# A change to a kernel

A Trainium2 kernel in raw Bass. Each change is traced through the code before it is run; then its result is given, and at the end why.

## The inputs

From the reference program:

~~~python
kernel_name = 'mk_xattn_seq_d2_seqx_r4_ddf4c1'
~~~

The reference program's inputs, by name, type and shape:

~~~text
x: float32 [4, 512, 256]
ctx_768: float32 [4, 1601, 192]
L0_xattn_Wq1: float32 [256, 1024]
L0_xattn_Wk1: float32 [256, 1024]
L0_xattn_Wv1: float32 [256, 1024]
L0_xattn_Wo1: float32 [1024, 256]
L0_xattn_bo1: float32 [256]
L0_xattn_Wq2: float32 [256, 1024]
L0_xattn_Wk2: float32 [192, 1024]
L0_xattn_Wv2: float32 [192, 1024]
L0_xattn_Wo2: float32 [1024, 256]
L0_xattn_bo2: float32 [256]
L0_xattn_Wp: float32 [256, 2048]
L0_xattn_bp: float32 [2048]
L0_xattn_Wf: float32 [1024, 256]
L0_xattn_bf: float32 [256]
L0_xattn_g1: float32 [256]
L0_xattn_b1: float32 [256]
L0_xattn_g2: float32 [256]
L0_xattn_b2: float32 [256]
L0_xattn_g3: float32 [256]
L0_xattn_b3: float32 [256]
L1_xattn_sq_w: float32 [256, 256]
L1_xattn_sk_w: float32 [256, 256]
L1_xattn_sv_w: float32 [256, 256]
L1_xattn_so_w: float32 [256, 256]
L1_xattn_so_b: float32 [256]
L1_xattn_cq_w: float32 [256, 256]
L1_xattn_ck_w: float32 [192, 256]
L1_xattn_cv_w: float32 [192, 256]
L1_xattn_co_w: float32 [256, 256]
L1_xattn_co_b: float32 [256]
L1_xattn_n1_g: float32 [256]
L1_xattn_n1_b: float32 [256]
L1_xattn_n2_g: float32 [256]
L1_xattn_n2_b: float32 [256]
L1_xattn_n3_g: float32 [256]
L1_xattn_n3_b: float32 [256]
L1_xattn_n4_g: float32 [256]
L1_xattn_n4_b: float32 [256]
L1_xattn_f1_w1: float32 [256, 1024]
L1_xattn_f1_b1: float32 [1024]
L1_xattn_f1_w2: float32 [1024, 256]
L1_xattn_f1_b2: float32 [256]
L1_xattn_f2_w1: float32 [256, 1024]
L1_xattn_f2_b1: float32 [1024]
L1_xattn_f2_w2: float32 [1024, 256]
L1_xattn_f2_b2: float32 [256]
~~~

## The kernel

This version passes the check below. Parts that the changes do not touch are left out, as marked.

~~~python
from contextlib import ExitStack
import concourse.bass as bass
from concourse import mybir
F32 = mybir.dt.float32
F32R = mybir.dt.float32r
ALU = mybir.AluOpType
ACT = mybir.ActivationFunctionType
AX = mybir.AxisListType
P = 128
B = 4
NQ = 512
DIM = 256
KT = DIM // P
# ... lines 14 to 22 left out
BANK = 512
class Attention:
    def __init__(self, name, layer, keys, cross):
        self.name, self.layer, self.keys, self.cross = name, layer, keys, cross
# ... lines 27 to 31 left out
        self.NG = B * self.groups_b
        self.kp = keys + keys % 2
        self.NC = -(-keys // P)
        self.NCP = -(-self.NC // 2)
        self.U = self.NCP * self.G
        self.scale = self.dh ** -0.5
        self.NB = -(-keys // BANK)
        self.blk = keys if self.NB == 1 else 402
        self.block_at = [0] if self.NB == 1 else [0, 400, 800, keys - 402]
        self.rows = self.inner // self.groups_b
# ... lines 42 to 45 left out
SELF0 = Attention("self0", 0, NQ, False)
CROSS0 = Attention("cross0", 0, SC, True)
SELF1 = Attention("self1", 1, NQ, False)
# ... lines 49 to 62 left out
class Program:
    def __init__(self, nc, ins, out, keep):
# ... lines 65 to 68 left out
        self.x = dram("x_scratch", [B, P, KT, NQ], F32)
        self.q, self.k, self.v, self.o = {}, {}, {}, {}
        for a in (SELF0, CROSS0, SELF1, CROSS1):
            self.q[a.name] = [dram(f"q_{p}_{a.name}", [a.NG, a.rows, NQ], F32) for p in ("hi", "lo")]
            self.k[a.name] = [dram(f"k_{p}_{a.name}", [a.NG, a.rows, a.kp], F32) for p in ("hi", "lo")]
            self.v[a.name] = dram(f"v_{a.name}", [a.NG, P, a.NC, P], F32)
            self.o[a.name] = [dram(f"o_{p}_{a.name}", [a.NG, P, NQ], F32) for p in ("hi", "lo")]
        self.maxima = [dram(f"maxima{n}", [32, P], F32) for n in range(2)]
        self.inverse = [dram(f"inverse{n}", [32, P], F32) for n in range(2)]
        self.vec = self.sbuf("vectors", [P, NVEC], F32)
        self.ones = self.sbuf("ones", [P, P], F32)
# ... lines 80 to 82 left out
    def sbuf(self, name, shape, dt):
        return self.keep.enter_context(self.nc.sbuf_tensor(name, shape, dt))
    def sem(self, name):
        handle = self.phase_sems.enter_context(self.nc.semaphore(name))
        self.handles.append(handle)
        return handle
# ... lines 89 to 96 left out
        at = VEC_AT[name] + t
        return self.vec[:, at:at + 1]
def setup_phase(pr):
# ... lines 100 to 102 left out
    with ExitStack() as st:
# ... lines 104 to 109 left out
        def _(pool):
            nc.gpsimd.memset(pr.ones[:], 1.0)
# ... lines 112 to 120 left out
def project_phase(pr, name, after=None, ff=None, attn=None, x_in=None, x_out=None):
# ... lines 122 to 126 left out
    cross = a is not None and a.cross
    qt = a.inner // P if attn else 0
    kcols = ([(0, NQ)] if not cross else [(0, 402), (402, 400), (802, 400), (1202, 400)]) if attn else []
    vhalf = a.inner // min(a.inner, BANK) if attn else 0
    vw = a.inner // vhalf if attn else 0
    NV = a.NC if attn else 0
    AHEAD = {("mean", 0), ("var", 0), ("scale", 0), ("shift", 0), ("after", 0), ("after", 1), ("residual", 0)}
    prologue = [("after", 0), ("after", 1), ("residual", 0)] * bool(after)
    prologue += [("mean", 0), ("var", 0), ("scale", 0), ("shift", 0)]
    qs = [("q", m) for m in range(qt)]
    ks = [("k", m) for m in range(qt * len(kcols))]
    vs = [("v", ch) for ch in range(NV)]
    kvs = sorted(ks + vs, key=lambda step: (step[1] + 0.5) / len(ks if step[0] == "k" else vs))
# ... lines 140 to 151 stand in the diff
        order = ([("swap_x", 0)] + qs[:4] + [("context", 0)] + qs[4:] + [("after", 0), ("after", 1),
                 ("residual", 0)] + kvs[:2] + [("mean", 0)] + kvs[2:5] + [("var", 0)] + kvs[5:8] + [("scale", 0)]
                 + kvs[8:10] + [("shift", 0)] + kvs[10:])
    elif attn:
        order = ([("swap_x", 0)] + qs[:4] + [("mean", 0)] + qs[4:6] + [("var", 0)] + qs[6:] + kvs[:5]
                 + [("scale", 0)] + kvs[5:] + [("shift", 0)])
    else:
        order = gates + [("after", 0)] + outs + [("swap_x", 0), ("after", 1), ("residual", 0), ("mean", 0),
                                                 ("var", 0), ("scale", 0), ("shift", 0)]
    last_order = [s for s in order if s not in AHEAD]
    def d_tiles(kind):
        return {"mean": 1, "var": 1, "q": 1, "k": 1, "out": 1, "gate": int(geglu)}.get(kind, 0)
# ... lines 164 to 166 left out
    ND, NA = sum(d_tiles(k) for k, _ in order), sum(a_tiles(k) for k, _ in order)
    GR = 2 if geglu else 3
    NAB = 2 if after else 4
    NSPLIT = qt * (1 + len(kcols))
    SPL = 4
    VPL = 4 if cross and ff else 2
    uses = [len(range(s, NSPLIT, SPL)) for s in range(SPL)]
    v_uses = [len(range(s, NV, VPL)) for s in range(VPL)]
    split_no = {step: n for n, step in enumerate(s for s in order if s[0] in "qk")}
# ... lines 176 to 179 left out
    def sem(what):
        return pr.sem(f"{name}_{what}")
# ... lines 182 to 187 left out
    HALVES = [slice(0, NQ // 2), slice(NQ // 2, NQ)]
    centred = sem("centred")
    squared, inverted, rooted, scaled = sem("squared"), sem("inverted"), sem("rooted"), sem("scaled")
# ... lines 191 to 195 left out
    with ExitStack() as st:
        def sb(what, shape, dt=F32):
            return st.enter_context(nc.sbuf_tensor(f"{name}_{what}", shape, dt))
# ... lines 199 to 203 left out
        if after:
            ko = after[0].groups_b
            wo = weight(after[1], P, ko, DIM)
# ... lines 207 to 213 left out
        x = sb("x", [P, KT, NQ])
        x_from = sb("x_from", [P, KT, NQ]) if after else x
        xc, sq = sb("xc", [P, KT, NQ]), sb("sq", [P, KT, NQ])
        ud = sq if ff and attn else sb("ud", [P, KT, NQ])
        var, dev = sb("var", [P, NQ]), sb("dev", [P, NQ])
        z = [[sb(f"z{ln}_{h}", [P, KT, NQ], F32R) for h in ("hi", "lo")] for ln in range(n_ln)]
        ln_vectors = [x_[1:3] for x_ in (ff, attn) if x_]
        if after:
            o = [sb(f"o_{h}", [P, ko, NQ], F32R) for h in ("hi", "lo")]
        if ff:
            u = [sb(f"u_{h}", [P, FT, NQ], F32R) for h in ("hi", "lo")]
            gate = sb("gate", [P, GR, NQ])
            uf = sb("uf", [P, 2, NQ]) if geglu else gate
        if attn:
            sp_hi, sp_lo = sb("split_hi", [P, SPL, NQ], F32R), sb("split_lo", [P, SPL, NQ], F32R)
            v_sb = sb("v_sb", [P, VPL, a.groups_b * P])
            if cross:
                ctx_raw = sb("ctx_raw", [P, 2, SCP])
                c = [sb(f"c_{h}", [P, 2, SCP], F32R) for h in ("hi", "lo")]
        ps = st.enter_context(nc.psum_tensor(f"{name}_ps", [P, 8, BANK], F32))
        pieces, split_by = [], {}
        for which, hi, lo, p, t, n in weights:
            src = pr.ins[which].rearrange("(t p) n -> p t n", p=p)
            for_context = cross and which in attn[4:6]
# ... lines 238 to 257 left out
        def product3(out, w, wsl, y, ysl, kts):
            n = 0
            for kt in range(kts):
                for wi, yi in ((0, 0), (0, 1), (1, 0)):
                    last = nc.tensor.matmul(out, w[wi][(slice(None), kt) + wsl], y[yi][(slice(None), kt) + ysl],
                                            start=(n == 0), stop=(n == 3 * kts - 1))
                    n += 1
            return last
        def product5(out, x_, xsl, y, ysl):
# ... lines 267 to 270 left out
            for n, (p_, r_) in enumerate(pairs):
                last = nc.tensor.matmul(out, p_[:, xsl], r_[:, ysl], start=(n == 0), stop=(n == 4))
            return last
# ... lines 274 to 279 left out
        def _(sp):
            def load_x(b):
                sp.dma_start(x_from[:], x_in[bass.ds(b, 1)].rearrange("b p t n -> (b p) t n")).then_inc(x_loaded, 16)
            def load_o(b):
                for h in range(2):
                    sp.dma_start(words(o[h][:]), pr.o[after[0].name][h][bass.ds(b * ko, ko)]
# ... lines 286 to 298 left out
            def element(b, steps, more):
                d = ac = 0
                if after and more:
                    sp.wait_ge(r_read, KT * (b + 1))
                    load_x(b + 1)
                for kind, m in steps:
                    if kind == "swap_x":
# ... lines 306 to 312 left out
                    elif (kind, m) == ("after", 1) and more > 1:
                        sp.wait_ge(r_tile, KT * (b + 2))
                        load_o(b + 2)
                    elif kind == "context":
# ... lines 317 to 319 left out
                    elif kind == "q":
                        store_split(b, (kind, m), d, pr.q[a.name], m, 0, NQ)
# ... lines 322 to 335 left out
            for i, piece in enumerate(pieces):
# ... lines 337 to 339 left out
                if after and i + 1 == min(NR, split_by[after[1]]):
                    load_o(0)
            if cross:
                load_context(0)
            if after:
                sp.wait_ge(r_tile, KT)
                load_o(1)
            with sp.Fori(0, B - 2, 1) as b:
                element(b, order, 2)
            element(B - 2, order, 1)
# ... lines 350 to 367 left out
        def _(pe):
            def element(b, steps):
# ... lines 370 to 378 left out
                def statistic(src):
                    out = d_bank()
                    for kt in range(KT):
                        last = nc.tensor.matmul(out, pr.mean_ones[:], src[:, kt, :],
                                                start=(kt == 0), stop=(kt == KT - 1))
                    last.then_inc(d_tile, 1)
                for kind, m in steps:
                    of = nxt if m == 0 else b
                    if kind == "after":
                        if m == 0:
                            pe.wait_ge(w_split, split_by[after[1]])
# ... lines 390 to 394 left out
                    elif kind == "mean":
                        if m:
                            pe.wait_ge(d_read, 1 + d_count(b, d))
                        elif after:
# ... lines 399 to 402 left out
                    elif kind == "var":
# ... lines 404 to 419 left out
                    elif kind in ("q", "k", "v"):
                        pe.wait_ge(w_split, len(pieces))
                        if kind == "q" or not cross:
# ... lines 423 to 429 left out
                        elif kind == "k":
                            t, c0, w = k_place(m)
                            rows, cols, out = slice(t * P, (t + 1) * P), slice(c0, c0 + w), d_bank()[:, 0:w]
                            if cross:
                                last = product5(out, wk, rows, c, cols)
                            else:
                                last = product3(out, wk, (rows,), src, (cols,), KT)
                            last.then_inc(d_tile, 1)
                        else:
                            r = a.chunk_rows(m)
                            for hf in range(vhalf):
                                rows, cols = slice(m * P, m * P + r), slice(hf * vw, (hf + 1) * vw)
                                out = a_bank()[0:r, 0:vw]
                                if cross:
                                    last = product5(out, c, rows, wv, cols)
                                else:
                                    last = product3(out, src, (rows,), wv, (cols,), KT)
                                last.then_inc(a_tile, 1)
# ... lines 448 to 452 left out
            with pe.Fori(0, B - 1, 1) as b:
                element(b, order)
            element(B - 1, last_order)
        @block.scalar
        def _(act):
            def element(b, steps):
# ... lines 459 to 466 left out
                for kind, m in steps:
                    of = nxt if m == 0 else b
                    if kind == "mean":
# ... lines 470 to 472 left out
                    elif kind == "scale":
                        for n, half in enumerate(HALVES):
                            act.wait_ge(inverted, 2 * ln_no(m, of) + n + 1)
                            nc.scalar.activation(dev[:, half], var[:, half], ACT.Sqrt).then_inc(rooted, 1)
                    elif kind == "shift":
# ... lines 478 to 480 left out
                        for n, half in enumerate(HALVES):
                            act.wait_ge(scaled, 2 * ln_no(m, of) + n + 1)
                            for kt in range(KT):
                                last = nc.scalar.activation(z[m][0][:, kt, half], ud[:, kt, half], ACT.Identity,
                                                            bias=pr.vcol(ln_vectors[m][1], kt))
                            last.then_inc(z_hi_done, 1)
# ... lines 487 to 498 left out
                    elif kind == "context":
                        act.wait_ge(ctx_loaded, 16 * (b + 1))
                        nc.scalar.copy(c[0][:], ctx_raw[:]).then_inc(ctx_hi_done, 1)
                    elif kind in ("q", "k"):
                        n, w = split_no[kind, m], NQ if kind == "q" else k_place(m)[2]
# ... lines 504 to 528 left out
            with act.Fori(0, B - 1, 1) as b:
                element(b, order)
            element(B - 1, last_order)
        @block.vector
        def _(dve):
            def element(b, steps):
# ... lines 535 to 543 left out
                for kind, m in steps:
                    of = nxt if m == 0 else b
                    if kind == "residual":
# ... lines 547 to 549 left out
                        for t in range(KT):
                            dve.wait_ge(r_tile, KT * nxt + t + 1)
                            nc.vector.scalar_tensor_tensor(out=x[:, t, :], in0=ps[:, 6 + t, :],
                                                           scalar=pr.vcol(after[2], t), in1=x_from[:, t, :],
                                                           op0=ALU.add, op1=ALU.add).then_inc(r_read, 1)
                    elif kind == "mean":
                        mean = tile_here()
                        for half in HALVES:
                            for kt in range(KT):
                                last = nc.vector.tensor_tensor(xc[:, kt, half], x[:, kt, half], mean[:, half],
                                                               ALU.subtract)
                            last.then_inc(centred, 1)
                        dve.wait_ge(centred, 2 * ln_no(m, of) + 2)
                        dve.sem_inc(d_read, 1)
                    elif kind == "var":
                        nc.vector.tensor_scalar(var[:], tile_here(), EPS, None, ALU.add).then_inc(d_read, 1)
                        dve.wait_ge(d_read, 1 + d_count(b, d) + 1)
                        for half in HALVES:
                            nc.vector.reciprocal(var[:, half], var[:, half]).then_inc(inverted, 1)
                    elif kind == "scale":
                        for n, half in enumerate(HALVES):
                            dve.wait_ge(rooted, 2 * ln_no(m, of) + n + 1)
                            for kt in range(KT):
                                last = nc.vector.scalar_tensor_tensor(
                                    out=ud[:, kt, half], in0=xc[:, kt, half],
                                    scalar=pr.vcol(ln_vectors[m][0], kt), in1=dev[:, half],
                                    op0=ALU.mult, op1=ALU.mult)
                            last.then_inc(scaled, 1)
                    elif kind == "shift":
                        for n, half in enumerate(HALVES):
                            dve.wait_ge(z_hi_done, 2 * ln_no(m, of) + n + 1)
                            for kt in range(KT):
                                last = nc.vector.scalar_tensor_tensor(
                                    out=z[m][1][:, kt, half], in0=ud[:, kt, half],
                                    scalar=pr.vcol(ln_vectors[m][1], kt), in1=z[m][0][:, kt, half].bitcast(F32),
                                    op0=ALU.add, op1=ALU.subtract)
                        last.then_inc(z_done, 1)
                    elif kind == "gate":
                        if geglu:
# ... lines 589 to 591 left out
                            nc.vector.scalar_tensor_tensor(
                                out=uf[:, m % GR, :], in0=t, scalar=pr.vcol(ff[4], m), in1=gate[:, m % GR, :],
                                op0=ALU.add, op1=ALU.mult).then_inc(d_read, 1)
# ... lines 595 to 598 left out
                    elif kind == "context":
# ... lines 600 to 602 left out
                    elif kind == "out":
                        nc.vector.scalar_tensor_tensor(out=x[:, m, :], in0=tile_here(), scalar=pr.vcol(ff[6], m),
                                                       in1=x[:, m, :], op0=ALU.add, op1=ALU.add)\
                            .then_inc(d_read, 1)
                    elif kind in ("q", "k"):
                        n, w = split_no[kind, m], NQ if kind == "q" else k_place(m)[2]
# ... lines 609 to 626 left out
            with dve.Fori(0, B - 1, 1) as b:
                element(b, order)
            element(B - 1, last_order)
def attend_narrow(pr, name, a):
    nc = pr.nc
    pr.start_phase()
    NC, KP, S, NB, NG = a.NC, a.kp, a.keys, a.NB, a.NG
    SLOTS = 3 if a.cross else 4
# ... lines 635 to 638 left out
    MXB, SCB = 4, 3
    LEAD = 4 if a.cross else 5
    OS = 3
    T = NG * NC
    HALF = NQ // 2
    LAST = a.chunk_rows(NC - 1)
    NV = 1 + (LAST < P)
    BACK = 1 if a.cross else 2
    INVERT_AT = NC + 4 if a.cross else 2 * NC
    HIGH_AT = NC + 10 if a.cross else 3 * NC
    def pairs_by(tau):
        return min(NG * PAIRS, -(-PAIRS * (NC + LEAD + tau + 1) // NC))
    def sem(what):
        return pr.sem(f"{name}_{what}")
    loaded = [sem(f"loaded{s}") for s in range(SLOTS)]
    v_loaded = [sem(f"v_loaded{s}") for s in range(SLOTS)]
    fill_set, minus_set, filled, pad_set = sem("fill_set"), sem("minus_set"), sem("filled"), sem("pad_set")
    item_done, item_read, max_done, turned = sem("item_done"), sem("item_read"), sem("max_done"), sem("turned")
    max_stored, row_loaded = ([sem(f"{what}{n}") for n in range(2)] for what in ("max_stored", "row_loaded"))
    st_done, exp_done, pv_done, pv_copied = sem("st_done"), sem("exp_done"), sem("pv_done"), sem("pv_copied")
    den_loaded, inv_loaded = ([sem(f"{what}{s}") for s in range(OS)] for what in ("den_loaded", "inv_loaded"))
    inverted, inv_stored, divided = sem("inverted"), sem("inv_stored"), sem("divided")
    o_hi_done, o_lo_done = sem("o_hi_done"), sem("o_lo_done")
    o_stored = [sem(f"o_stored{s}") for s in range(OS)]
    with ExitStack() as st:
        def sb(what, shape, dt=F32):
            return st.enter_context(nc.sbuf_tensor(f"{name}_{what}", shape, dt))
        kst = [sb(f"k_stack{s}", [P, 2, KP], F32R) for s in range(SLOTS)]
        qst = [sb(f"q_stack{s}", [P, 2, NQ], F32R) for s in range(SLOTS)]
        v = [sb(f"v{s}", [P, NC, P]) for s in range(SLOTS)]
        prob = sb("prob", [P, RC, 4, BANK])
# ... lines 670 to 672 left out
        o_full = sb("o_full", [P, OS, NQ])
        den, inv = sb("den", [P, OS, 16]), sb("inv", [P, OS, NQ])
        o_hi, o_lo = sb("o_hi", [P, OS, NQ], F32R), sb("o_lo", [P, OS, NQ], F32R)
        mx = st.enter_context(nc.psum_tensor(f"{name}_mx", [P, MXB, BANK], F32))
        sc = st.enter_context(nc.psum_tensor(f"{name}_sc", [P, SCB, BANK], F32))
        pv = st.enter_context(nc.psum_tensor(f"{name}_pv", [P, BANK], F32))
# ... lines 679 to 686 left out
        def _(sp):
# ... lines 688 to 703 left out
            def store_maxima(n):
# ... lines 705 to 707 left out
                sp.dma_start(pr.maxima[n % 2].rearrange("c (b i) -> b c i", b=4), row_turned[:, n % 2, :])\
                    .then_inc(max_stored[n % 2], 16)
            def load_maxima(n):
                sp.wait_ge(max_stored[n % 2], 16 * (n // 2 + 1))
                sp.dma_start(words(qst[n % SLOTS][63:P:64]),
                             pr.maxima[n % 2][0:16].rearrange("(r j t) i -> r j (t i)", r=2, j=2))\
                    .then_inc(row_loaded[n % 2], 16)
            def load_sums(n):
                sp.wait_ge(pv_copied, n + 1)
                sp.dma_start(den[:, n % OS, :], o_full[16:P:32, n % OS, :].rearrange("h (x i) -> h x i", x=32))\
                    .then_inc(den_loaded[n % OS], 16)
            def store_inverses(n):
                sp.wait_ge(inverted, n + 1)
                if n >= 2:
                    sp.wait_ge(inv_loaded[(n - 2) % OS], 16 * ((n - 2) // OS + 1))
                sp.dma_start(pr.inverse[n % 2][0:16].rearrange("c (y i) -> (c y) i", i=16), den[:, n % OS, :])\
                    .then_inc(inv_stored, 16)
            def load_inverses(n):
                sp.wait_ge(inv_stored, 16 * (n + 1))
                if n >= OS:
                    sp.wait_ge(divided, n - OS + 1)
                rows = pr.inverse[n % 2][0:16].rearrange("(h u c) i -> h u (c i)", h=4, u=1)
                sp.dma_start(inv[:, n % OS, :], rows.to_broadcast([4, 32, NQ])).then_inc(inv_loaded[n % OS], 16)
            def store(n):
# ... lines 732 to 734 left out
            def at(step, n):
                if 0 <= n < NG:
                    step(n)
# ... lines 738 to 742 left out
            for i in range(NG + BACK + 1):
                if a.cross:
# ... lines 745 to 747 left out
                    at(store_inverses, i - 1)
                    at(load_inverses, i - 1)
                    at(store_maxima, i + 1)
                    at(load_maxima, i + 1)
                    at(store, i - 1)
                else:
                    at(store_maxima, i + 1)
                    at(store_inverses, i - 2)
                    at(load_maxima, i + 1)
                    at(load_inverses, i - 2)
# ... lines 758 to 760 left out
                    at(store, i - 3)
            for s in range(OS):
                sp.wait_ge(o_stored[s], 32 * len(range(s, NG, OS)))
        @block.gpsimd
        def _(pool):
# ... lines 766 to 769 left out
            nc.gpsimd.memset(row_max[:], 0.0).then_inc(pad_set, 1)
            def divide(i):
                pool.wait_ge(pv_copied, i + 1)
                pool.wait_ge(inv_loaded[i % OS], 16 * (i // OS + 1))
                nc.gpsimd.tensor_tensor(o_full[:, i % OS, :], o_full[:, i % OS, :], inv[:, i % OS, :], ALU.mult)\
                    .then_inc(divided, 1)
            def low_part(i):
                pool.wait_ge(o_hi_done, i + 1)
                nc.gpsimd.tensor_tensor(o_lo[:, i % OS, :], o_full[:, i % OS, :],
                                        o_hi[:, i % OS, :].bitcast(F32), ALU.subtract).then_inc(o_lo_done, 1)
            for i in range(NG):
# ... lines 781 to 783 left out
        def _(pe):
            def maxima(p0, p1):
                for g in range(2 * p0, 2 * p1):
                    i, j, t, nb, r = item_of(g)
                    if g % NI == 0:
                        pe.wait_ge(loaded[i % SLOTS], 16 * 6 * (i // SLOTS + 1))
                    if g == 0:
                        pe.wait_ge(filled, 16 * 5 * SLOTS)
                    if g >= MXB:
                        pe.wait_ge(item_read, g - MXB + 1)
                    rows, at = slice(64 * r, 64 * r + 63), a.block_at[nb]
                    nc.tensor.matmul(mx[:, g % MXB, 0:a.blk], qst[i % SLOTS][rows, j, t * P:(t + 1) * P],
                                     kst[i % SLOTS][rows, j, at:at + a.blk], start=True, stop=True)\
                        .then_inc(item_done, 1)
            def scores(i, ch, j):
# ... lines 799 to 801 left out
                for r in range(2):
# ... lines 803 to 805 left out
                    rows = slice(64 * r, 64 * r + 64)
                    nc.tensor.matmul(sc[0:keys, e % SCB, :], kst[i % SLOTS][rows, j, ch * P:ch * P + keys],
                                     qst[i % SLOTS][rows, j, :], start=True, stop=True).then_inc(st_done, 1)
            def values(tau, half):
                i, ch = divmod(tau, NC)
                keys, cols = a.chunk_rows(ch), slice(half * HALF, (half + 1) * HALF)
                if ch == 0:
                    cols = slice(0, NQ)
# ... lines 814 to 821 left out
                for h in range(4):
                    last = nc.tensor.matmul(pv[32 * h:32 * h + 32, cols], v[i % SLOTS][0:keys, ch, 32 * h:32 * h + 32],
                                            prob[0:keys, tau % RC, h, cols],
                                            start=(ch == 0), stop=(ch == NC - 1 and half == 1))
                last.then_inc(pv_done, 2 if ch == 0 else 1)
            maxima(0, pairs_by(-1))
            for tau in range(T):
                i, ch = divmod(tau, NC)
                p0, p1 = pairs_by(tau - 1), pairs_by(tau)
                cut = p0 + (p1 - p0 + 1) // 2
                scores(i, ch, 0)
                maxima(p0, cut)
# ... lines 834 to 836 left out
                maxima(cut, p1)
                if tau:
                    values(tau - 1, 1)
            values(T - 1, 0)
            values(T - 1, 1)
        @block.scalar
        def _(act):
            def fill_rows():
                act.wait_ge(minus_set, 1)
                for s in range(SLOTS):
                    act.dma_start(words(kst[s][63:P:64]), fill[0:2]).then_inc(filled, 16)
                    for r in range(2):
                        zero = fill[2:17]
                        act.dma_start(words(kst[s][64 * r + 3:64 * r + 60:4]), zero).then_inc(filled, 16)
                        act.dma_start(words(qst[s][64 * r + 3:64 * r + 60:4]), zero[:, :, 0:NQ]).then_inc(filled, 16)
                act.wait_ge(filled, 16 * 5 * SLOTS)
            def raw_copy(i):
# ... lines 854 to 856 left out
                nc.scalar.copy(o_full[:, i % OS, :], pv[:]).then_inc(pv_copied, 1)
            def high_part(i):
                act.wait_ge(divided, i + 1)
                if i >= OS:
                    act.wait_ge(o_stored[i % OS], 32 * (i // OS))
                nc.scalar.copy(o_hi[:, i % OS, :], o_full[:, i % OS, :]).then_inc(o_hi_done, 1)
            fill_rows()
            for tau in range(T):
# ... lines 865 to 867 left out
                if tau >= HIGH_AT and (tau - HIGH_AT) % NC == 0:
                    high_part((tau - HIGH_AT) // NC)
# ... lines 870 to 877 left out
            raw_copy(NG - 1)
            for i in range((T - 1 - HIGH_AT) // NC + 1, NG):
                high_part(i)
        @block.vector
        def _(dve):
            def turn(i):
                dve.wait_ge(item_read, (i + 1) * NI)
# ... lines 885 to 890 left out
            def invert(i):
                dve.wait_ge(den_loaded[i % OS], 16 * (i // OS + 1))
                nc.vector.reciprocal(den[:, i % OS, :], den[:, i % OS, :]).then_inc(inverted, 1)
            def blocks(g0, g1):
                for g in range(g0, g1):
                    i, j, t, nb, r = item_of(g)
                    c = 8 * r + 4 * j + t
                    dst = blk_max[:, i % 2, c, nb:nb + 1] if NB > 1 else row_max[:, i % 2, c:c + 1]
                    dve.wait_ge(item_done, g + 1)
                    nc.vector.reduce_max(dst, mx[:, g % MXB, 0:a.blk], AX.X).then_inc(item_read, 1)
                    if g % NI == NI - 1:
                        turn(i)
            dve.wait_ge(pad_set, 1)
            blocks(0, 2 * pairs_by(-1))
            for tau in range(T):
                if tau >= INVERT_AT and (tau - INVERT_AT) % NC == 0:
                    invert((tau - INVERT_AT) // NC)
                blocks(2 * pairs_by(tau - 1), 2 * pairs_by(tau))
            for i in range((T - 1 - INVERT_AT) // NC + 1, NG):
                invert(i)
def attend_wide(pr, name, a):
    nc = pr.nc
    pr.start_phase()
    NC, NCP, KP, S, NB, NG = a.NC, a.NCP, a.kp, a.keys, a.NB, a.NG
    SLOTS = 3 if a.cross else 5
    RC = 3 if a.cross else 4
    OS = 3 if a.cross else 4
    PAIRS = 4 * NB
    NI = 2 * PAIRS
    E = 2 * NC
    MXB, SCB = 4, 3
    LEAD = 3
# ... lines 923 to 937 stand in the diff
    loaded2 = [sem(f"loaded_second{s}") for s in range(SLOTS)]
    v_loaded = [sem(f"v_loaded{s}") for s in range(SLOTS)]
    minus_set, pad_set = sem("minus_set"), sem("pad_set")
    item_done, item_read, max_done, turned = sem("item_done"), sem("item_read"), sem("max_done"), sem("turned")
    max_stored, row_loaded = ([sem(f"{what}{n}") for n in range(2)] for what in ("max_stored", "row_loaded"))
# ... lines 943 to 950 stand in the diff
        def sb(what, shape, dt=F32):
            return st.enter_context(nc.sbuf_tensor(f"{name}_{what}", shape, dt))
        kst = [sb(f"k_stack{s}", [P, 2, KP], F32R) for s in range(SLOTS)]
        qst = [sb(f"q_stack{s}", [P, 2, NQ], F32R) for s in range(SLOTS)]
        k2 = [sb(f"k_second{s}", [65, 2, KP], F32R) for s in range(SLOTS)]
# ... lines 956 to 966 stand in the diff
        pv = st.enter_context(nc.psum_tensor(f"{name}_pv", [P, BANK], F32))
        block = st.enter_context(nc.Block())
        def pair_of(p):
            i, m = divmod(p, PAIRS)
            return i, m // NB, m % NB
        def step_of(i, cp, k, h):
            return i * E + 4 * cp + 2 * k + h
        def prob_of(w, h):
            return prob[:, w % RC, h]
        @block.sync
        def _(sp):
# ... lines 978 to 996 left out
                    sp.wait_ge(pv_done, (n - SLOTS + 1) * NC)
                sp.dma_start(v[s][:, 0:full, :], vs[:, 0:full, :]).then_inc(v_loaded[s], 16)
                if full < NC:
                    sp.dma_start(v[s][0:LAST, full:NC, :], vs[0:LAST, full:NC, :]).then_inc(v_loaded[s], 16)
            def store_maxima(n):
                sp.wait_ge(turned, n + 1)
                if n >= 2:
                    sp.wait_ge(row_loaded[n % 2], 16 * (n // 2))
                sp.dma_start(pr.maxima[n % 2].rearrange("c (b i) -> b c i", b=4), row_turned[:, n % 2, :])\
                    .then_inc(max_stored[n % 2], 16)
            def load_maxima(n):
# ... lines 1008 to 1025 stand in the diff
                    sp.dma_start(dst[n], words(src[:, n % OS, :])).then_inc(o_stored[n % OS], 16)
            def at(step, n):
                if 0 <= n < NG:
                    step(n)
            for n in range(SLOTS - 1):
                load_kq(n)
                load_second(n)
                load_v(n)
# ... lines 1034 to 1046 stand in the diff
                else:
                    at(store_maxima, i + 1)
                    at(load_maxima, i + 1)
# ... lines 1050 to 1066 stand in the diff
            def add(i, m):
                cp, h = pool_sums[m]
                pool.wait_ge(exp_done, step_of(i, cp, 1, h) + 1)
                if cp == 1:
                    if i:
                        pool.wait_ge(merged, (i - 1) * 2 + h + 1)
                    other = prob_of(i * NCP, h)
                else:
                    pool.wait_ge(pool_sum, i * len(pool_sums) + m - 1)
                    other = prob_sum[:, h]
                nc.gpsimd.tensor_tensor(prob_sum[:, h], prob_of(i * NCP + cp, h), other, ALU.add)\
# ... lines 1078 to 1086 stand in the diff
                    add(i, m)
                    if not dve_sums:
                        merge(i, m)
        @block.tensor
        def _(pe):
            def maxima(p0, p1):
                for p in range(p0, p1):
                    i, t, nb = pair_of(p)
                    if p % PAIRS == 0:
                        pe.wait_ge(loaded[i % SLOTS], 16 * 6 * (i // SLOTS + 1))
                    for h in range(2):
                        n = 2 * place(p) + h
                        if n >= MXB:
                            pe.wait_ge(item_read, n - MXB + 1)
                        rows, at = slice(64 * h, 64 * h + 64), a.block_at[nb]
                        nc.tensor.matmul(mx[:, n % MXB, 0:a.blk], qst[i % SLOTS][rows, h, t * P:(t + 1) * P],
                                         kst[i % SLOTS][rows, h, at:at + a.blk], start=True, stop=True)\
                            .then_inc(item_done, 1)
            def scores(w, k, h):
                i, cp = divmod(w, NCP)
# ... lines 1107 to 1109 left out
                    pe.wait_ge(row_loaded[i % 2], 16 * (i // 2 + 1))
                    if i == 0:
                        pe.wait_ge(minus_set, SLOTS)
                keys, k0 = a.chunk_rows(ch), ch * P
                if e >= SCB:
                    pe.wait_ge(exp_done, e - SCB + 1)
                out = sc[0:keys, e % SCB, :]
                nc.tensor.matmul(out, kst[s][:, h, k0:k0 + keys], qst[s][:, h, :], start=True, stop=False)
                nc.tensor.matmul(out, k2[s][:, h, k0:k0 + keys], q2[s][:, h, :], start=False, stop=True)\
                    .then_inc(st_done, 1)
            def denominators(i):
                n = 2 * den_place(i)
# ... lines 1122 to 1131 stand in the diff
                for ch in a.pair(cp):
                    if ch == 0:
                        pe.wait_ge(v_loaded[i % SLOTS], 16 * NV * (i // SLOTS + 1))
                        if i:
                            pe.wait_ge(pv_copied, i)
                    pe.wait_ge(exp_done, step_of(i, cp, ch % 2, 1) + 1)
                    keys = a.chunk_rows(ch)
                    for h in range(2):
                        last = nc.tensor.matmul(pv[64 * h:64 * h + 64, :], v[i % SLOTS][0:keys, ch, 64 * h:64 * h + 64],
                                                prob_of(w, h)[0:keys, ch % 2, :], start=(ch == 0), stop=(ch == NC - 1))
                    last.then_inc(pv_done, 1)
            def sums_at(w):
                if w >= DEN_AT and (w - DEN_AT) % NCP == 0 and (w - DEN_AT) // NCP < NG:
                    denominators((w - DEN_AT) // NCP)
            maxima(0, pairs_by(-1))
            for w in range(T):
# ... lines 1148 to 1159 stand in the diff
            def raw_copy(i):
                act.wait_ge(pv_done, (i + 1) * NC)
                if i >= OS:
                    act.wait_ge(o_lo_done, i - OS + 1)
                nc.scalar.copy(o_full[:, i % OS, :], pv[:]).then_inc(pv_copied, 1)
            def high_part(i):
                act.wait_ge(divided, i + 1)
                if i >= OS:
                    act.wait_ge(o_stored[i % OS], 32 * (i // OS))
                nc.scalar.copy(o_hi[:, i % OS, :], o_full[:, i % OS, :]).then_inc(o_hi_done, 1)
            def prob_free(w, h):
                i, cp = divmod(w, NCP)
# ... lines 1172 to 1177 left out
            for w in range(T):
                i, cp = divmod(w, NCP)
                if cp == 1 and i:
                    raw_copy(i - 1)
                if w >= HIGH_AT and (w - HIGH_AT) % NCP == 0:
                    high_part((w - HIGH_AT) // NCP)
# ... lines 1184 to 1192 left out
            raw_copy(NG - 1)
            for i in range((T - 1 - HIGH_AT) // NCP + 1, NG):
                high_part(i)
        @block.vector
        def _(dve):
            def turn(i):
                dve.wait_ge(item_read, 2 * place(i * PAIRS + PAIRS - 1) + 2)
# ... lines 1200 to 1203 left out
                    dve.wait_ge(max_stored[i % 2], 16 * (i // 2))
                nc.vector.transpose(row_turned[:, i % 2, :], row_max[:, i % 2, :]).then_inc(turned, 1)
            def blocks(p0, p1):
                for p in range(p0, p1):
                    i, t, nb = pair_of(p)
                    for h in range(2):
                        n, c = 2 * place(p) + h, 4 * h + t
                        dst = blk_max[:, i % 2, c, nb:nb + 1] if NB > 1 else row_max[:, i % 2, c:c + 1]
                        dve.wait_ge(item_done, 2 * p + h + 1)
                        nc.vector.reduce_max(dst, mx[:, n % MXB, 0:a.blk], AX.X).then_inc(item_read, 1)
                    if p % PAIRS == PAIRS - 1:
                        turn(i)
# ... lines 1216 to 1228 stand in the diff
                    dve.wait_ge(exp_done, step_of(i, cp, 0, h) + 1)
# ... lines 1230 to 1245 stand in the diff
                nc.vector.tensor_tensor(o_lo[:, i % OS, :], o_full[:, i % OS, :],
                                        o_hi[:, i % OS, :].bitcast(F32), ALU.subtract).then_inc(o_lo_done, 1)
# ... lines 1248 to 1258 stand in the diff
                late(low_part, w, HIGH_AT)
def build(nc, ins, out):
    with ExitStack() as keep:
        pr = Program(nc, ins, out, keep)
        w0, w1 = "L0_xattn_", "L1_xattn_"
        setup_phase(pr)
        project_phase(pr, "p0", x_in=ins["x"],
                      attn=(SELF0, w0 + "g1", w0 + "b1", w0 + "Wq1", w0 + "Wk1", w0 + "Wv1"))
        attend_wide(pr, "a0", SELF0)
        project_phase(pr, "p1", x_in=ins["x"], x_out=pr.x, after=(SELF0, w0 + "Wo1", w0 + "bo1"),
                      attn=(CROSS0, w0 + "g2", w0 + "b2", w0 + "Wq2", w0 + "Wk2", w0 + "Wv2"))
        attend_wide(pr, "a1", CROSS0)
        project_phase(pr, "p2", x_in=pr.x, x_out=pr.x, after=(CROSS0, w0 + "Wo2", w0 + "bo2"),
# ... lines 1272 to 1274 left out
        project_phase(pr, "p3", x_in=pr.x, x_out=pr.x, after=(SELF1, w1 + "so_w", w1 + "so_b"),
# ... lines 1276 to 1278 left out
        project_phase(pr, "p4", x_in=pr.x, x_out=out, after=(CROSS1, w1 + "co_w", w1 + "co_b"),
# ... lines 1280 to 1283 left out
def kernel(**inputs):
# ... lines 1285 to 1296 left out
    arrays["vec"] = _np.ascontiguousarray(
        _np.concatenate([arr[n].reshape(w, P) for n, w in VECTORS]).T)
# ... lines 1299 to 1310 left out
    out = nc.dram_tensor("out_x", (B, P, KT, NQ), F32, kind="ExternalOutput").ap()
# ... lines 1312 to 1314 left out
    return _np.ascontiguousarray(got.transpose(0, 3, 2, 1).reshape(B, NQ, DIM))
~~~

## The check

Each version is built for the chip and then run in the instruction-level simulator with its race detector on. The run must end, and the outputs must be finite and agree with the reference within bounds. A version can fail by a data race, a semaphore race, a deadlock, NaN or inf, wrong values, a read of memory that it has not written, or a refusal by the build. The simulator fills memory that was never written with NaN and refuses most reads of bytes that still belong to an earlier tile.

## Change 1, to the kernel above

~~~diff
--- before.py
+++ after.py
@@ -140,12 +140,12 @@
     gates = [("gate", m) for m in range(FT)] + [("gate_end", 0)]
     outs = [("out", m) for m in range(KT)]
     if ff and attn and cross:
-        order = (gates[:1] + [("context", 0)] + gates[1:] + outs + [("after", 0), ("mean", 1), ("swap_x", 0)]
+        order = (gates[:1] + [("context", 0)] + gates[1:] + [("after", 0)] + outs + [("mean", 1), ("swap_x", 0)]
                  + ks[:2] + [("var", 1), ("after", 1)] + ks[2:4] + [("scale", 1)] + ks[4:6] + [("shift", 1)]
                  + ks[6:] + [("residual", 0)] + qs + [("mean", 0)] + vs[:3] + [("var", 0)] + vs[3:6]
                  + [("scale", 0)] + vs[6:8] + [("shift", 0)] + vs[8:])
     elif ff and attn:
-        order = (gates + outs + [("after", 0), ("mean", 1), ("swap_x", 0), ("var", 1), ("after", 1),
+        order = (gates + [("after", 0)] + outs + [("mean", 1), ("swap_x", 0), ("var", 1), ("after", 1),
                                  ("scale", 1), ("shift", 1), ("residual", 0)] + qs[:1] + [("mean", 0)] + qs[1:]
                  + ks[:1] + [("var", 0)] + ks[1:] + vs[:2] + [("scale", 0), ("shift", 0)] + vs[2:])
     elif attn and cross:
@@ -923,15 +923,17 @@
     T = NG * NCP
     LAST = a.chunk_rows(NC - 1)
     NV = 1 + (LAST < P)
-    DEN_AT, DIVIDE_AT, HIGH_AT = NCP + 2, NCP + 5, NCP + 6
+    DEN_AT, DIVIDE_AT, HIGH_AT = NCP + 2, NCP + 4, NCP + 5
     pool_sums = [(cp, h) for cp in range(1, min(NCP, 6)) for h in range(2)]
     dve_sums = [(cp, h) for cp in range(6, NCP) for h in range(2)]
     def pairs_by(w):
         return min(NG * PAIRS, -(-PAIRS * (NCP + LEAD + w + 1) // NCP))
+    def cut(w):
+        return (pairs_by(w - 1) + pairs_by(w) + 1) // 2
     def place(p):
-        return p + sum(pairs_by(i * NCP + DEN_AT - 1) <= p for i in range(NG))
+        return p + sum(cut(i * NCP + DEN_AT) <= p for i in range(NG))
     def den_place(i):
-        return pairs_by(i * NCP + DEN_AT - 1) + i
+        return cut(i * NCP + DEN_AT) + i
     def sem(what):
         return pr.sem(f"{name}_{what}")
     loaded = [sem(f"loaded{s}") for s in range(SLOTS)]
@@ -943,8 +945,6 @@
     st_done, exp_done, pv_done, pv_copied = sem("st_done"), sem("exp_done"), sem("pv_done"), sem("pv_copied")
     pool_sum, dve_sum, merged, den_done = sem("pool_sum"), sem("dve_sum"), sem("merged"), sem("den_done")
     inverted, inv_turned = sem("inverted"), sem("inv_turned")
-    inv_stored = [sem(f"inv_stored{n}") for n in range(2)]
-    inv_loaded = [sem(f"inv_loaded{s}") for s in range(OS)]
     divided, o_hi_done, o_lo_done = sem("divided"), sem("o_hi_done"), sem("o_lo_done")
     o_stored = [sem(f"o_stored{s}") for s in range(OS)]
     with ExitStack() as st:
@@ -956,11 +956,13 @@
         q2 = [sb(f"q_second{s}", [65, 2, NQ], F32R) for s in range(SLOTS)]
         v = [sb(f"v{s}", [P, NC, P]) for s in range(SLOTS)]
         prob = sb("prob", [P, RC, 2, 2, BANK])
-        prob_sum, chunk_sum = sb("prob_sum", [P, 2, 2, BANK]), sb("chunk_sum", [P, 2, NQ])
+        prob_sum = sb("prob_sum", [P, 2, 2, BANK])
+        CS = 1 if a.cross else 2
+        chunk_sum = sb("chunk_sum", [P, CS, 2, NQ])
         blk_max = sb("blk_max", [P, 2, 8, NB]) if NB > 1 else None
         row_max, row_turned = sb("row_max", [P, 2, 32]), sb("row_turned", [P, 2, 32])
-        inv_cols, inv_rows = sb("inv_cols", [P, 2, 32]), sb("inv_rows", [P, 2, 32])
-        o_full, inv = sb("o_full", [P, OS, NQ]), sb("inv", [P, OS, NQ])
+        den, inv_cols, inv = sb("den", [P, NQ]), sb("inv_cols", [P, 16]), sb("inv", [P, NQ])
+        o_full = sb("o_full", [P, OS, NQ])
         o_hi, o_lo = sb("o_hi", [P, OS, NQ], F32R), sb("o_lo", [P, OS, NQ], F32R)
         mx = st.enter_context(nc.psum_tensor(f"{name}_mx", [P, MXB, BANK], F32))
         sc = st.enter_context(nc.psum_tensor(f"{name}_sc", [P, SCB, BANK], F32))
@@ -1008,18 +1010,6 @@
                 sp.wait_ge(max_stored[n % 2], 16 * (n // 2 + 1))
                 sp.dma_start(words(q2[n % SLOTS][64:65]), pr.maxima[n % 2][0:8].rearrange("(o h t) i -> o h (t i)", o=1, h=2))\
                     .then_inc(row_loaded[n % 2], 16)
-            def store_inverses(n):
-                sp.wait_ge(inv_turned, n + 1)
-                if n >= 2:
-                    sp.wait_ge(inv_loaded[(n - 2) % OS], 16 * ((n - 2) // OS + 1))
-                sp.dma_start(pr.inverse[n % 2].rearrange("c (b i) -> b c i", b=4), inv_rows[:, n % 2, :])\
-                    .then_inc(inv_stored[n % 2], 16)
-            def load_inverses(n):
-                sp.wait_ge(inv_stored[n % 2], 16 * (n // 2 + 1))
-                if n >= OS:
-                    sp.wait_ge(divided, n - OS + 1)
-                rows = pr.inverse[n % 2][0:8].rearrange("(h u t) i -> h u (t i)", h=2, u=1)
-                sp.dma_start(inv[:, n % OS, :], rows.to_broadcast([2, 64, NQ])).then_inc(inv_loaded[n % OS], 16)
             def store(n):
                 sp.wait_ge(o_lo_done, n + 1)
                 for dst, src in zip(pr.o[a.name], (o_hi, o_lo)):
@@ -1034,13 +1024,11 @@
                 if n == 0:
                     store_maxima(0)
                     load_maxima(0)
-            for i in range(NG + 4):
+            for i in range(NG + 3):
                 if a.cross:
                     at(load_kq, i + SLOTS - 1)
                     at(load_second, i + SLOTS - 1)
                     at(load_v, i + SLOTS - 1)
-                    at(store_inverses, i - 1)
-                    at(load_inverses, i - 1)
                     at(store_maxima, i + 1)
                     at(load_maxima, i + 1)
                     at(store, i - 1)
@@ -1050,17 +1038,14 @@
                     at(load_kq, i + SLOTS - 1)
                     at(load_second, i + SLOTS - 1)
                     at(load_v, i + SLOTS - 1)
-                    at(store_inverses, i - 2)
-                    at(load_inverses, i - 2)
-                    at(store, i - 4)
+                    at(store, i - 3)
             for s in range(OS):
                 sp.wait_ge(o_stored[s], 32 * len(range(s, NG, OS)))
         @block.gpsimd
         def _(pool):
             pr.clear_old(pool)
             nc.gpsimd.memset(row_max[:], 0.0).then_inc(pad_set, 1)
-            nc.gpsimd.memset(inv_cols[:], 0.0).then_inc(pad_set, 1)
-            pool.wait_ge(pad_set, 2)
+            pool.wait_ge(pad_set, 1)
             for s in range(SLOTS):
                 nc.gpsimd.memset(k2[s][64:65].bitcast(F32), -1.0).then_inc(minus_set, 1)
                 pool.wait_ge(minus_set, s + 1)
@@ -1078,9 +1063,9 @@
                     .then_inc(pool_sum, 1)
             def merge(i, h):
                 pool.wait_ge(pool_sum, i * 2 + h + 1)
-                if i:
-                    pool.wait_ge(den_done, i)
-                nc.gpsimd.tensor_tensor(chunk_sum[:, h, :], prob_sum[:, h, 0, :], prob_sum[:, h, 1, :], ALU.add)\
+                if i >= CS:
+                    pool.wait_ge(den_done, i - CS + 1)
+                nc.gpsimd.tensor_tensor(chunk_sum[:, i % CS, h, :], prob_sum[:, h, 0, :], prob_sum[:, h, 1, :], ALU.add)\
                     .then_inc(merged, 1)
             for i in range(NG):
                 for m in range(len(pool_sums)):
@@ -1122,10 +1107,8 @@
                 pe.wait_ge(merged, 2 * (i + 1))
                 pe.wait_ge(item_read, n - MXB + 1)
                 for h in range(2):
-                    for t in range(4):
-                        c = 4 * h + t
-                        last = nc.tensor.matmul(mx[:, n % MXB, c:c + 1], chunk_sum[:, h, t * P:(t + 1) * P],
-                                                pr.ones[:, 0:1], start=True, stop=True)
+                    last = nc.tensor.matmul(mx[64 * h:64 * h + 64, n % MXB, :], pr.ones[:, 0:64],
+                                            chunk_sum[:, i % CS, h, :], start=True, stop=True)
                 last.then_inc(den_done, 1)
             def values(w):
                 i, cp = divmod(w, NCP)
@@ -1148,12 +1131,13 @@
                 for ch in a.pair(w % NCP):
                     for h in range(2):
                         scores(w, ch % 2, h)
-                sums_at(w)
-                maxima(pairs_by(w - 1), pairs_by(w))
+                maxima(pairs_by(w - 1), cut(w))
                 if w:
                     values(w - 1)
+                sums_at(w)
+                maxima(cut(w), pairs_by(w))
             values(T - 1)
-            for w in range(T, NG * NCP + DEN_AT):
+            for w in range(T, T + DEN_AT):
                 sums_at(w)
         @block.scalar
         def _(act):
@@ -1216,13 +1200,13 @@
             def invert(i):
                 n = 2 * den_place(i)
                 dve.wait_ge(den_done, i + 1)
-                if i >= 2:
-                    dve.wait_ge(inv_turned, i - 1)
-                nc.vector.reciprocal(inv_cols[:, i % 2, 0:8], mx[:, n % MXB, 0:8]).then_inc(item_read, 2)
+                nc.vector.transpose(den[:], mx[:, n % MXB, :]).then_inc(item_read, 2)
                 dve.wait_ge(item_read, n + 2)
-                if i >= 2:
-                    dve.wait_ge(inv_stored[i % 2], 16 * (i // 2))
-                nc.vector.transpose(inv_rows[:, i % 2, :], inv_cols[:, i % 2, :]).then_inc(inv_turned, 1)
+                nc.vector.reciprocal(inv_cols[:], den[:].rearrange("p (k i) -> p k i", i=32)[:, :, 0])\
+                    .then_inc(inverted, 1)
+                dve.wait_ge(inverted, i + 1)
+                nc.vector.transpose(inv[:], inv_cols[:].rearrange("p (k o) -> p k o", o=1).to_broadcast([P, 16, 32]))\
+                    .then_inc(inv_turned, 1)
             def last_sums(i):
                 for n, (cp, h) in enumerate(dve_sums):
                     rows = a.chunk_rows(2 * cp)
@@ -1230,16 +1214,16 @@
                     dve.wait_ge(pool_sum, (i + 1) * len(pool_sums) - 2 + h + 1)
                     nc.vector.tensor_tensor(prob_sum[0:rows, h, 0, :], prob_sum[0:rows, h, 0, :],
                                             prob_of(i * NCP + cp, h)[0:rows, 0, :], ALU.add).then_inc(dve_sum, 1)
-                if i:
-                    dve.wait_ge(den_done, i)
+                if i >= CS:
+                    dve.wait_ge(den_done, i - CS + 1)
                 for h in range(2):
                     dve.wait_ge(dve_sum, 2 * i + h + 1)
-                    nc.vector.tensor_tensor(chunk_sum[:, h, :], prob_sum[:, h, 0, :], prob_sum[:, h, 1, :],
+                    nc.vector.tensor_tensor(chunk_sum[:, i % CS, h, :], prob_sum[:, h, 0, :], prob_sum[:, h, 1, :],
                                             ALU.add).then_inc(merged, 1)
             def divide(i):
                 dve.wait_ge(pv_copied, i + 1)
-                dve.wait_ge(inv_loaded[i % OS], 16 * (i // OS + 1))
-                nc.vector.tensor_tensor(o_full[:, i % OS, :], o_full[:, i % OS, :], inv[:, i % OS, :], ALU.mult)\
+                dve.wait_ge(inv_turned, i + 1)
+                nc.vector.tensor_tensor(o_full[:, i % OS, :], o_full[:, i % OS, :], inv[:], ALU.mult)\
                     .then_inc(divided, 1)
             def low_part(i):
                 dve.wait_ge(o_hi_done, i + 1)
@@ -1248,11 +1232,12 @@
             def late(step, w, at):
                 if w >= at and (w - at) % NCP == 0 and (w - at) // NCP < NG:
                     step((w - at) // NCP)
-            dve.wait_ge(pad_set, 2)
+            dve.wait_ge(pad_set, 1)
             blocks(0, pairs_by(-1))
             for w in range(T + HIGH_AT):
+                blocks(pairs_by(w - 1), cut(w))
                 late(invert, w, DEN_AT)
-                blocks(pairs_by(w - 1), pairs_by(w))
+                blocks(cut(w), pairs_by(w))
                 if dve_sums:
                     late(last_sums, w, NCP + 1)
                 late(divide, w, DIVIDE_AT)
~~~

### Trace

1. Hunks in order.
 - project_phase `order`: ("after", 0) moves ahead of `outs`; touches PSUM bank 6 work and PE order.
 - Constants: DIVIDE_AT and HIGH_AT each drop by one; new `cut`, `place`, `den_place`.
 - Semaphores `inv_stored`, `inv_loaded` go.
 - Buffers: `chunk_sum` gains CS slots, `inv_cols` becomes [P,16], new `den` [P,NQ]; `inv` goes from OS slots to a single [P,NQ].
 - sync queue: `store_inverses` and `load_inverses` go; loop NG+3, self stores at i-3.
 - pool: one memset less, `pad_set` reaches 1; `merge` uses slot i % CS.
 - PE: denominators become two ones-matmuls filling bank n % 4; `sums_at` moves between the two halves of the maxima.
 - DVE: invert becomes transpose, reciprocal, transpose; divide reads `inv[:]` and waits on `inv_turned`.

2. Project hunk. PE's ("after", 0) precedes the two `outs`. The residual reads `ps[:, 6 + t, :]` only after `r_tile` and still comes much later, so x is not updated earlier. `AHEAD` still drops the step from `last_order`. PE's own waits for "after" are left out; nothing printed conflicts.

3. Bank sequence. SELF0: keys 512, so NC=4, NCP=2, NB=1, PAIRS=4. `pairs_by(w)` = min(4·NG, 2(w+6)). DEN_AT=4, DIVIDE_AT=6, HIGH_AT=7. pairs_by(3)=18, pairs_by(4)=20, cut(4)=19. So den_place(0)=19, n=38, bank 2; pair 19 has place 20, items 40 and 41. PE issues maxima to pair 18, the sums, then pair 19; DVE reads blocks(18,19), inverts, then blocks(19,20). `item_read` goes 38 to 40 by the transpose's increment of 2. The item reusing bank 2 is 42 and waits for 39, met only by that increment. The sequence is consistent.

4. Are the new matmuls legal? Stationary `pr.ones[:, 0:64]` is [128,64], moving is [128,512] F32, and output is partitions 64h to 64h+63 of one 2 KiB bank: the same shape of output as the `pv` matmuls. The two heads use different quadrants, so the second start does not clear the first's bits. Legal.

5. The arithmetic of invert. Bank rows 0-63 all hold S0(col), rows 64-127 S1(col). After 32×32 transposes, den[32a+i, 32k+j] = S(32k+i). Taking j=0 gives inv_cols[32a+i,k] = 1/S(32k+i); transposing its broadcast gives inv[·,32k+j] = 1/S(32k+j). Right by value. The input of the second transpose has shape [P,16,32] against a [P,512] output; whether the builder accepts this is not something the Trainium skill settles, but the element counts agree.

6. chunk_sum slots. SELF0, CS=2: merge(i) waits `den_done` i-1, which says denominators(i-2) has read the slot. CROSS0, CS=1: last_sums(i) waits `den_done` i. Program order cannot block it: with NCP=7, last_sums is at 7i+8 and denominators(i-1) at 7i+2. Ordered, with no cycle.

7. Removed waits. The old divide waited for `inv_loaded[i % OS]`, and the old load waited for `divided` n-OS+1 before refilling a slot. Now `inv` is one buffer, written by invert(i) and read by divide(i). Does anything keep invert(i+1) from preceding divide(i)? In the DVE loop `late(invert, w, DEN_AT)` stands before `late(divide, w, DIVIDE_AT)`.
 SELF0 by hand: w=4 runs invert(0); w=5 neither; w=6 has (6-4)/2=1, so invert(1) runs first, then (6-6)/2=0, divide(0). So divide(0) reads the reciprocals of group 1. Every group but the last is affected: divide(i) and invert(i+1) share w=2i+6. No line waits for `divided` before the inv transpose.

8. Is that also unordered? divide(i) waits `pv_copied` i+1 and `inv_turned` i+1; invert(i+1) raises `inv_turned` to i+2, so divide's wait covers only the older transpose. At w=6, blocks(23,24) lies between; pair 23 ends group 5, so with NG above 5 `turn` waits on `item_read` from a later DVE instruction. Since VectorE is strict FIFO, that may cover the transpose by completion, leaving plain wrong data there.
 At the tail the maxima are used up: pairs_by reaches 4·NG at w=2·NG-6. For w=2·NG-4 up to 2·NG+2, `blocks(cut(w), pairs_by(w))` is empty and self has no `dve_sums`. There the transpose writing `inv[:]` is followed directly by divide's tensor_tensor reading `inv[:]`, with both divide waits already met. The Trainium skill on VectorE says a same-engine read after write without a semaphore can be stale, and that the DRAIN does not make it safe. The surrounding code waits on its own semaphores for that reason, as in `dve.wait_ge(inverted, i + 1)`. So this pair is unordered.

9. CROSS0 for comparison: NC=13, NCP=7 (the four blocks and kcols fit about 1600 keys); invert(i) at 7i+9, divide(i) at 7i+11, invert(i+1) at 7i+16. The single buffer holds there. The fault is SELF0's alone.

10. Remaining places. `sp` stores at i-3 within NG+3 trips reach NG-1. `pad_set` has one memset and waits of 1. The extra `sums_at` range T to T+DEN_AT is guarded by NG. Space falls, since `inv` loses OS-1 slots of 2 KiB per partition while `den` and one chunk_sum slot add less in the self case.

11. Weighing. `inv` lost its slots while divide stayed two steps after invert, which for NCP=2 is a whole group: the next group's reciprocal replaces it first. That would give finite wrong values at the final comparison. Before that comparison, the tail of SELF0 should show the race detector the inv transpose and divide with no wait between. The forecast is a data race on `inv`, with wrong values as the alternative should the detector take same-engine order as enough.

Verdict before the run: it fails with a data race (chance of passing: 4 in 100).

### Result

The version failed with a data race.

~~~text
RaceCondition: Single-core race (core 0)
READ(a0_inv) without proper synchronization with prior op WRITE(a0_inv) which is DVE instruction #559, but this READ is only synchronized with DVE instructions through #558.
Prior Instruction I-6263 : DVE StreamTranspose wait:S[a0_inverted]>=29 out=[dt.float32@a0_inv_set:[[512, 128], [1, 512]]] in=[dt.float32@a0_inv_cols_set:[[16, 128], [1, 16], [0, 32]]]  update:S[a0_inv_turned]++1
Current Instruction I-6266 : DVE TensorTensor wait:S[a0_inv_turned]>=28 out=[dt.float32@a0_o_full_set+1536:[[2048, 128], [1, 512]]] in=[dt.float32@a0_o_full_set+1536:[[2048, 128], [1, 512]], dt.float32@a0_inv_set:[[512, 128], [1, 512]]] op=AluOpType.mult  update:S[a0_divided]++1
~~~

## Trying a fix

Steps 7 and 8 found this. Write #559 waits for `a0_inverted` 29, so it is `invert(28)`; the read waits for `a0_inv_turned` 28, so it is `divide(27)`. A repair must finish each divide before the next inversion; swapping their calls does so without another slot.

~~~diff
--- before.py
+++ after.py
@@ -1237,9 +1237,9 @@
             for w in range(T + HIGH_AT):
                 blocks(pairs_by(w - 1), cut(w))
+                late(divide, w, DIVIDE_AT)
                 late(invert, w, DEN_AT)
                 blocks(cut(w), pairs_by(w))
                 if dve_sums:
                     late(last_sums, w, NCP + 1)
-                late(divide, w, DIVIDE_AT)
                 late(low_part, w, HIGH_AT)
 def build(nc, ins, out):
~~~

Now `divide(i)` sees only `invert(i)`, covered by `inv_turned` i+1. Before `invert(i+1)` overwrites `inv`, its waits on `item_read` and `inverted` cover later VectorE instructions, hence the divide too. The earlier divide could stall on `pv_copied`, but `raw_copy(i)` stands at 2i+3 in self and 7i+8 in cross, before it. No space is added. The remaining risk is a fault in the cross or projection phases that the first stop hid. Chance of passing: 87 in 100.

The patched version passed the check.

The run confirms that the swap cures the fault: each divide of SELF0 now precedes the next inversion. It was not run on a chip. The cause's "must finish each divide before the next inversion" is too strong, since two slots of `inv`, chosen by i % 2, would also keep the two groups apart. In SELF0 the next inversion now stands behind the divide and its `pv_copied` wait, which the inversion's own `den_done` wait already implies. No hunk was tested alone.

## Why change 1 failed

The rule that decides the case, from the message and the Trainium skill's VectorE page, is that a VectorE read after a VectorE write needs a semaphore wait that covers that write, or an explicit drain. Before the change, `inv[:, i % OS, :]` with the `inv_loaded` and `divided` waits protected this read. A chip would be harmed (not run): by the code, `invert(i+1)` overwrites the single `inv` before `divide(i)` reads it, so earlier groups divide by another group's sums whatever the timing. A wait that covered the newer write would order the read of the message and still leave these values wrong; the read has to come before that write, or the groups need separate slots.

The trace in hindsight. Steps 7 and 8 decided it. The recount holds: den_place(0)=19, n=38; the first inversion whose trip has no block left is at 2·NG-4.

Step 10 is false: "`den` and one chunk_sum slot add less". With OS=4, `inv` loses 3·2048=6144 bytes per partition; `den` adds 2048 and the slot 4096, 6144 in all. The smaller inverse columns and the dropped rows make the fall, 448 bytes.

Step 8's "both divide waits already met" is true, though not argued for `pv_copied`: group i+1's `values` waits for `pv_copied` i+1, and PE issues it before the sums that invert(i+1) waits for. Step 2 left the project phase's PE waits unseen.

Step 11's "divide stayed two steps after invert" is false: the diff shortened that distance from three trips to two.

The result settles the broadcast doubt of step 5: the build accepted it. Step 7's wrong values appear in no run; the patched version has neither fault.

To carry over. When a rotating buffer becomes a single one, list the loop trips of its writer and reader for the smallest period, here NCP=2, and check that each read precedes the next write. A wait counting only the older write does not order a newer one already issued.
